# A change to a kernel

A Trainium2 kernel in raw Bass. Each change is traced through the code before it is run; then its result is given, and at the end why.

## The inputs

From the reference program:

~~~python
kernel_name = 'mk_seq_postln_d1_jaxref_r4_e1f632'
~~~

The reference program's inputs, by name, type and shape:

~~~text
L0_attn_X: float32 [8, 1024, 256]
L0_attn_W_Q: float32 [256, 256]
L0_attn_W_K: float32 [256, 256]
L0_attn_W_V: float32 [256, 256]
L0_ffn_w_gate: float32 [704, 256]
L0_ffn_w_up: float32 [704, 256]
L0_ffn_w_down: float32 [256, 704]
~~~

## The kernel

This version passes the check below. Parts that the changes do not touch are left out, as marked.

~~~python
from contextlib import ExitStack
import concourse.bass as bass
from concourse import mybir
F32 = mybir.dt.float32
F32R = mybir.dt.float32r
ALU = mybir.AluOpType
ACT = mybir.ActivationFunctionType
AX_X = mybir.AxisListType.X
NB = 8
L = 1024
D = 256
F = 704
P = 128
QB = 16
NT = L // P
TILES = NB * NT
DH = D // P
CW = 512
FC = 6
FP = FC * P
FH = F // 2
LAST = F - (FC - 1) * P
GAMMA = 0.9
EPS = 1e-5
DTW = 2 * L - P
MAGIC = 2.0 ** 22
SUBNORMAL = 1.5
FLOOR = SUBNORMAL * MAGIC
TIES_DOWN = 1.0 + 2.0 ** -22
MIN_SCALE = 1e-12
LAG = 6
OPEN = 3
WARM = 34
WARM_KEYS = (12, 16)
WARM_VALUES = 5
BLOCKS = 5
LAST_TILE = TILES - 1
R2_BEHIND = 3
SMOOTH = LAST_TILE - 2
FIRST_CROSSING, LAST_CROSSING = 2, LAST_TILE - 1
QUADS = 4
QUAD = P // QUADS
SPLIT = (384, 320)
SPLIT_AT = (0, 384)
PARTS = 3
PART = (240, 240, 224)
PART_AT = (0, 240, 480)
def half_of(b):
    return (b + 1) % 2
def live(i):
    return 0 <= i < TILES
def crosses(i):
    return FIRST_CROSSING <= i <= LAST_CROSSING
def crossing(i):
    return i - FIRST_CROSSING + 1
def wait(eng, sem, value):
    if value > 0:
        eng.wait_ge(sem, value)
def rotation(s):
    b, j = divmod(s, NT)
    if j == 0 and b < NB:
        return 0, 2 * b + 1
    if b < NB - 1 and j in (2, 4, 6):
        return {2: (1, 2 * b + 2), 4: (0, 2 * b + 2), 6: (1, 2 * b + 3)}[j]
    return None
def rotation_count(which, c):
    return 4 * (c // 2) + 2 * (c % 2) + (1 - which) - 3
def values_chunk(s):
    b, j = divmod(s, NT)
    return {3: 2 * b + 2, 7: 2 * b + 3}.get(j) if b < NB - 1 else None
def split_chunk(s):
    b, j = divmod(s, NT)
    return {1: 2 * b + 2, 5: 2 * b + 3}.get(j) if b < NB - 1 else None
def rotation_is_urgent(s):
    return s % NT == NT - 1
def build(nc, x, xt, wq, wk, wv, wg, wu, wd, decay, rope, ident_in, out):
# ... lines 77 to 79 left out
    with ExitStack() as ctx:
        def sb(name, shape, dt=F32):
            return ctx.enter_context(nc.sbuf_tensor(name, shape, dt))
        def sb_before(name, shape):
            with nc.sbuf_tensor(name, shape, F32) as t:
                return t
        def ps(name, shape):
            return ctx.enter_context(nc.psum_tensor(name, shape, F32))
        def sem(name):
            return ctx.enter_context(nc.semaphore(name))
# ... lines 90 to 92 left out
        wgu_l = sb("wgu_l", [P, DH, 2, F], F32R)
        wd_h = sb("wd_h", [P, FC, D], F32R)
        wd_l = sb("wd_l", [P, FC, D], F32R)
        w_first = sb_before("first_gate_up", [P, 2, 2, 2 * D])
# ... lines 97 to 142 left out
        parking = nc.dram_tensor("parking", [2, 2, P, CW], F32, kind="Internal").ap()
        ps_s = ps("ps_s", [P, 2, CW])
        ps_t = ps("ps_t", [P, 2, 4, P])
        ps_g = ps("ps_g", [P, 2, CW])
        ps_oy = ps("ps_oy", [P, 2, CW])
        ps_o = ps_oy[:, 0]
        ps_y = ps_oy[:, 1]
        r1 = ps_o[:, 0:D]
        r1_scratch = ps_o[:, D:2 * D]
# ... lines 152 to 235 left out
        r2_done = sem("r2_done")
        y2_done = sem("y2_done")
# ... lines 238 to 277 left out
        def landed_half(g):
            return landing[:, g, :].rearrange("p (a n i) -> p a n i", a=QUADS, n=NT // 2)
        def keys_by_quad(t):
            return t.rearrange("p n (a i) -> p a n i", a=QUADS)
        def half_of_keys(g):
            return slice(g * NT // 2, (g + 1) * NT // 2)
        def last_probs_at(g):
            return ps_s[:, g].rearrange("p (n q) -> p n q", n=NT // 2)
        def x_magnitude_at(i):
            if i == LAST_TILE:
                return ps_o[:, D:2 * D]
            return ps_s[:, 0, 0:D] if i == LAST_TILE - 1 else ps_y[:, D:2 * D]
        def xqt_at(i):
            return x_magnitude_at(i).rearrange("p (h n) -> p h n", h=DH)
        def gate_up_at(i, r):
            bank = ps_s[:, 1] if r == 2 and i == LAST_TILE - 1 else ps_g[:, r % 2]
            return bank[:, 0:2 * PART[r]].rearrange("p (g n) -> p g n", g=2)
        def last_gate_up_at(r):
            return (ps_g, ps_s)[r][:, :, 0:SPLIT[r]]
        def part(r):
            return slice(PART_AT[r], PART_AT[r] + PART[r])
        last_y = ps_g[:, 1, 0:D]
        last_out = rot_b[:, 0, 0:D]
        last_moments = (rot_b[:, 1, 0:6], rot_b[:, 1, 8:14])
# ... lines 302 to 307 left out
        last_h = [h[:, LAST_TILE % 2, SPLIT_AT[r]:SPLIT_AT[r] + SPLIT[r]] for r in range(2)]
        last_he = (ps_o[:, 0:SPLIT[0]], ps_g[:, 0, 0:SPLIT[1]])
        last_ht_h = xt_h[:].rearrange("p a n -> p (a n)")[:, 0:FP].rearrange("p (c n) -> p c n", c=FC)
        last_ht_l = xt_l[:].rearrange("p a n -> p (a n)")[:, 0:FP].rearrange("p (c n) -> p c n", c=FC)
# ... lines 312 to 316 left out
        ps_t_pair = ps_t[:].rearrange("p a b n -> p a (b n)")
        first_bank = (ps_g[:], ps_s[:], ps_t_pair)
        first_cos = (rot_a[:], h[:, :, 0:CW], prob[:].rearrange("p (a n) -> p a n", a=2))
        first_sin = (rot_b[:], ps_s[:], ps_t_pair)
        first_table = (rope_first[:, 2:4], rope_first[:, 0:2], rope_t[:, 2:4])
        first_v_bank = (ps_g[:], ps_t_pair)
        minus_ident = ht_h[:, 0, :]
        warm = ht_h[:, 1:3, :].rearrange("p a n -> p (a n)")
        def first_turned(t, r, a):
            if r == 1:
                return t[:, 0, a]
            at = half_of(0) * (DH * L) + a * L + (CW if r == 2 else 0)
            return t[:, at:at + CW]
        WG = FC + 3
        w_units = "p (u n) -> p u n"
        w_scale_buffers = (r2, yout, xv, hsc, r2)
        def w_values(m):
            if m == 2:
                return w_last[:]
            return w_first[:, m] if m < 2 else w_down[:, :, (m - 3) * FH:(m - 2) * FH]
        def w_magnitude(m):
            return ps_oy[:, :, 0:CW if m < 3 else FH]
        def w_scale(m, which):
            n = (CW if m < 3 else FH) // QB
            t = w_scale_buffers[m][:]
            if m == 3:
                t = t.rearrange("p a n -> p (a n)")
            return t[:, which * 2 * n:(which + 1) * 2 * n]
        def w_max(m):
            n = 2 * (CW if m < 3 else FH) // QB
            return ps_oy[:, 0, 0:n] if m == 2 else ps_t_pair[:, m % 3, 0:n]
        def w_blocks(t):
            return t.rearrange("p u (n k) -> p u n k", k=QB)
        def w_spread(m, which):
            n = (CW if m < 3 else FH) // QB
            return w_scale(m, which).rearrange(w_units, u=2).unsqueeze(3).to_broadcast([P, 2, n, QB])
        def w_bank(g):
            return ps_g[:, g % 2].rearrange("p (a n) -> p a n", a=4)
        @block.sync
        def _(sp):
            def load_gate_up(m):
                for g, w in enumerate((wg, wu)):
                    sp.dma_start(w_values(m)[:, :, g * D:(g + 1) * D],
                                 w[2 * m * P:2 * (m + 1) * P, :].rearrange("(u p) d -> p u d", p=P))\
                        .then_inc(w_arrived[m], 16)
            def load_last_gate_up():
                for g, w in enumerate((wg, wu)):
                    sp.dma_start(w_values(2)[:, 0, g * D:(g + 1) * D], w[4 * P:5 * P, :]).then_inc(w_arrived[2], 16)
                    sp.dma_start(w_values(2)[0:LAST, 1, g * D:(g + 1) * D], w[5 * P:F, :]).then_inc(w_arrived[2], 16)
            def load_projection(n):
                sp.dma_start(first_w[n].rearrange("p (a n) -> p a n", a=DH),
                             (wk, wq, wv)[n].rearrange("(a p) n -> p a n", p=P)).then_inc(wqkv_arrived[n], 16)
# ... lines 369 to 380 left out
            def load_residual(i):
                if live(i):
                    wait(sp, r1_done, i)
                    sp.dma_start(xres[:], x_tiles[i]).then_inc(xres_in, 16)
# ... lines 385 to 393 left out
            def load_rope(s):
                b, j = divmod(s, NT)
                if j in (1, 5) and b < NB - 1:
                    sp.wait_ge(rotmul_done, 8 * b + (2 if j == 1 else 6))
                    sp.dma_start(rope_t[:], rope[j // 4]).then_inc(rope_in, 16)
            def store(i):
                if live(i):
                    wait(sp, y2_done, i + 1)
                    sp.dma_start(out_tiles[i], yout[:]).then_inc(out_stored, 16)
            def park(i, g):
                if crosses(i):
                    sp.wait_ge(turned_done[g], crossing(i))
                    wait(sp, landed[g], 16 * QUADS * (crossing(i) - 2))
                    sp.dma_start(parking[i % 2, g], turned[:, g, :]).then_inc(parked[g], 16)
# ... lines 408 to 506 left out
        def _(pe):
            def product(dst, terms, last_inc, start=True, stop=True):
                n = len(terms)
                for i, (a_h, a_l, b_h, b_l) in enumerate(terms):
                    pe.matmul(dst, a_h, b_h, start=(start and i == 0), stop=False)
                    pe.matmul(dst, a_h, b_l, start=False, stop=False)
                    mm = pe.matmul(dst, a_l, b_h, start=False, stop=(stop and i == n - 1))
                if last_inc is not None:
                    mm.then_inc(last_inc, 1)
            def transposes(dst, sources, done):
                for i, src in enumerate(sources):
                    r = src.shape[0]
                    mm = pe.transpose(dst[:, i, 0:r], src, ident[0:r, 0:r])
                mm.then_inc(done, 1)
            def project(which, bank, xs, done):
                for m in range(2):
                    cols = slice(which * D + m * P, which * D + (m + 1) * P)
                    product(bank[:, m, :],
                            [(wqkv_h[:, a, cols], wqkv_l[:, a, cols], xs[0][:, a, :], xs[1][:, a, :])
                             for a in range(DH)], done if m == 1 else None)
            def values(bank, xs, done):
                for n in range(4):
                    rows = slice(n * P, (n + 1) * P)
                    product(bank[:, n // 2, (n % 2) * D:(n % 2 + 1) * D],
                            [(xs[0][:, a, rows], xs[1][:, a, rows], wqkv_h[:, a, 2 * D:], wqkv_l[:, a, 2 * D:])
                             for a in range(DH)], done if n % 2 else None)
            def first_values(c):
                bank, xs = first_v_bank[c], first_xt[c]
                for n in range(4):
                    rows = slice(n * P, (n + 1) * P)
                    product(bank[:, n // 2, (n % 2) * D:(n % 2 + 1) * D],
                            [(xs[0][:, a, rows], xs[1][:, a, rows], wqkv_h[:, a, 2 * D:], wqkv_l[:, a, 2 * D:])
                             for a in range(DH)], first_p_done[3 + c] if n % 2 else None, start=n % 2 == 0, stop=n % 2 == 1)
            def first_values_rest(c):
# ... lines 541 to 543 left out
                for n in range(2):
                    mm = pe.matmul(first_v_bank[c][:, n, :], minus_ident,
                                   v_h[:, at + 2 * n * D:at + 2 * (n + 1) * D], start=False, stop=True,
                                   skip_group_check=True)
                mm.then_inc(first_vrest_done[c], 1)
            def unread_products(dst, n):
                for _ in range(n):
                    mm = pe.matmul(dst, warm[:, 0:P], warm, start=True, stop=True)
                return mm
            def first_keys():
                bank, xs = first_bank[0], first_xt[0]
# ... lines 555 to 565 left out
                for m in range(2):
                    for a in range(DH):
                        mm = pe.matmul(bank[:, m, :], wqkv_l[:, a, cols[m]], xs[0][:, a, :], start=False,
                                       stop=a == DH - 1)
                mm.then_inc(first_p_done[0], 1)
            def weight_transposes(g):
                if g < FC:
                    pe.wait_ge(wquant_done, g // 2 + 1)
                    r = LAST if g == FC - 1 else P
                    sources = [w_values(g // 2)[0:r, g % 2, n * P:(n + 1) * P] for n in range(4)]
                else:
                    pe.wait_ge(wquant_done, BLOCKS)
                    sources = [w_down[:, u, c * P:(c + 1) * P] for c in (2 * (g - FC), 2 * (g - FC) + 1)
                               for u in range(2)]
                if g < 2:
                    pe.wait_ge(first_vl_done[0], 1)
                else:
                    pe.wait_ge(wtl_done, g - 1)
                if g in (2, 3):
                    pe.wait_ge(rotmul_done, 2)
                transposes(w_bank(g), sources, wt_done)
            def scores(i, kc):
                if live(i):
                    b, j = divmod(i, NT)
                    if i == 0 and kc == 0:
                        pe.wait_ge(first_kql_done[0], 2)
                        pe.wait_ge(first_kql_done[1], 2)
                    if i == 0 and kc == 1:
                        pe.wait_ge(first_kql_done[2], 2)
                    wait(pe, kql_done, 4 * b - (1 - kc) if j < 4 else 4 * b + 1)
                    wait(pe, exp_done, i)
                    def key(t, a):
                        at = half_of(b) * (DH * L) + a * L + kc * CW
                        return t[:, at:at + CW]
                    cols = slice((j % 4) * P, (j % 4 + 1) * P)
                    product(ps_s[:, kc, :],
                            [(q_h[:, j // 4, a, cols], q_l[:, j // 4, a, cols], key(k_h, a), key(k_l, a))
                             for a in range(DH)], s_done if kc == 1 else None)
            def prob_transposes(i, g):
                wait(pe, decayed, 2 * i + g + 1)
                if i == 0:
                    pe.wait_ge(first_vl_done[1], 1)
                else:
                    pe.wait_ge(ptl_done[g], i)
                if i == LAST_TILE:
                    wait(pe, exp_done, TILES)
                transposes(last_probs_at(g) if i == LAST_TILE else ps_t[:, g],
                           [prob[:, n * P:(n + 1) * P] for n in range(4 * g, 4 * g + 4)], pt_done)
            def over_keys(i, tiles):
                def val(t, n):
                    at = half_of(i // NT) * (NT * D) + n * D
                    return t[:, at:at + D]
                return [(pt_h[:, n, :], pt_l[:, n, :], val(v_h, n), val(v_l, n)) for n in tiles]
            def values_product_first(i):
                if live(i):
                    wait(pe, ptl_done[0], i + 1)
                    wait(pe, vl_done, 2 * (i // NT))
                    wait(pe, x1_done, i)
                    if i == 0:
                        pe.wait_ge(first_vl_done[0], 1)
                        pe.wait_ge(wgrid_done, BLOCKS)
                    product(ps_o[:, 0:D], over_keys(i, range(NT // 2)), o_first_done, stop=False)
            def values_product_second(i):
                if live(i):
                    wait(pe, ptl_done[1], i + 1)
                    product(ps_o[:, 0:D], over_keys(i, range(NT // 2, NT)), o_done, start=False)
            def x1_transposes(i):
                if live(i):
                    wait(pe, xq_done, i + 1)
                    transposes(xqt_at(i), [xv[:, a * P:(a + 1) * P] for a in range(DH)], xqt_done)
            def gate_up(i, r):
                if live(i):
                    wait(pe, xqtl_done, i + 1)
                    if r == 2 and i == LAST_TILE - 1:
                        wait(pe, ptl_done[1], TILES)
                    elif r == 2:
                        wait(pe, h_done, PARTS * i + 1)
                    else:
                        wait(pe, h_done, PARTS * i)
                    if i == 0:
                        pe.wait_ge(wtl_done, FC)
                    product(gate_up_at(i, r),
                            [(xqt_h[:, a, :], xqt_l[:, a, :], wgu_h[:, a, :, part(r)], wgu_l[:, a, :, part(r)])
                             for a in range(DH)], gu_done)
            def h_transposes(i, g):
                if live(i):
                    wait(pe, hq_done, 2 * i + g + 1)
                    h_row = h[:, i % 2, :]
                    transposes(ps_t[:, g], [h_row[:, n * P:(n + 1) * P] for n in range(4)] if g == 0 else
                               [h_row[:, 4 * P:5 * P], h_last[:]], ht_done)
            def down(i):
                if live(i):
                    wait(pe, htl_done, 2 * i + 2)
                    wait(pe, r2_done, i)
                    if i + 1 < LAST_TILE - 1:
                        wait(pe, xqtl_done, i + 2)
                    if i == 0:
                        pe.wait_ge(wtl_done, WG)
                    product(ps_y[:, 0:D], [(ht_h[:, n, :], ht_l[:, n, :], wd_h[:, n, :], wd_l[:, n, :])
                                           for n in range(FC - 1)], None, stop=False)
                    pe.matmul(ps_y[:, 0:D], ht_h[:, FC - 1, :], wd_h[:, FC - 1, :], start=False, stop=False)
                    mm = pe.matmul(ps_y[:, 0:D], ht_h[:, FC - 1, :], wd_l[:, FC - 1, :], start=False, stop=True)
                    if i == LAST_TILE - 3:
                        mm = unused_products(ps_y[:, D:2 * D], 18)
                    mm.then_inc(y_done, 1)
            def unused_products(dst, n):
                for _ in range(n):
                    mm = pe.matmul(dst, wd_h[:, 0, 0:P], wd_h[:, 1, :], start=True, stop=True)
                return mm
            def last_gate_up(r):
                wait(pe, xqtl_done, TILES)
                wait(pe, h_done, PARTS * LAST_TILE - 1 + r)
                for g in range(2):
                    cols = slice(SPLIT_AT[r], SPLIT_AT[r] + SPLIT[r])
                    product(last_gate_up_at(r)[:, g],
                            [(xqt_h[:, a, :], xqt_l[:, a, :], wgu_h[:, a, g, cols], wgu_l[:, a, g, cols])
                             for a in range(DH)], last_gu_done if g == 1 else None)
            def last_h_transposes(r):
                pe.wait_ge(last_hq_done, r + 1)
                wait(pe, htl_done, 2 * LAST_TILE)
                if r == 1:
                    pe.wait_ge(last_hcopy_done, 1)
                h_row = h[:, LAST_TILE % 2, :]
                transposes(ps_t[:, r], [h_last[:] if n == FC - 1 else h_row[:, n * P:(n + 1) * P]
                                        for n in range(3 * r, 3 * r + 3)], last_ht_done)
            def last_down(r):
                pe.wait_ge(last_htl_done, r + 1)
                if r == 0:
                    product(last_y, [(last_ht_h[:, n, :], last_ht_l[:, n, :], wd_h[:, n, :], wd_l[:, n, :])
                                     for n in range(3)], None, stop=False)
                else:
                    product(last_y, [(last_ht_h[:, n, :], last_ht_l[:, n, :], wd_h[:, n, :], wd_l[:, n, :])
                                     for n in range(3, FC - 1)], None, start=False, stop=False)
                    pe.matmul(last_y, last_ht_h[:, FC - 1, :], wd_h[:, FC - 1, :], start=False, stop=False)
                    pe.matmul(last_y, last_ht_h[:, FC - 1, :], wd_l[:, FC - 1, :], start=False, stop=True)\
                        .then_inc(last_y_done, 1)
            def project_next(which, c):
                if c == 1:
                    pe.wait_ge(first_xl_done[1], 1)
                else:
                    pe.wait_ge(xtl_done, c - 1)
                project(which, ps_g, (xt_h, xt_l), k_done if which else q_done)
            def values_next(c):
                pe.wait_ge(xtl_done, c - 1)
                values(ps_g, (xt_h, xt_l), v_done)
            pe.wait_ge(warm_set, 1)
            unread_products(ps_s[:, 0, 0:D], WARM)
            first_keys()
            pe.wait_ge(wqkvl_done, 2)
            project(0, first_bank[1], first_xt[0], first_p_done[1])
            unread_products(ps_t_pair[:, 1, 0:D], WARM_KEYS[0]).then_inc(unread_done, 1)
            pe.wait_ge(first_mul_done[0], 2)
            unread_products(ps_g[:, 0, 0:D], WARM_KEYS[1])
            pe.wait_ge(first_xl_done[1], 1)
            pe.wait_ge(wscale_done, 2)
            project(1, first_bank[2], first_xt[1], first_p_done[2])
            pe.wait_ge(wqkvl_done, 3)
            pe.wait_ge(first_mul_done[0], 2)
            first_values(0)
            pe.wait_ge(first_rot_done[1], 2)
            unread_products(ps_s[:, 0, 0:D], WARM_VALUES)
            first_values_rest(0)
            unread_products(ps_s[:, 0, 0:D], WARM_VALUES)
            pe.wait_ge(ident_arrived, 16)
            weight_transposes(0)
            scores(0, 0)
            weight_transposes(1)
            pe.wait_ge(first_rot_done[2], 2)
            pe.wait_ge(wscale_done, BLOCKS)
            first_values(1)
            scores(0, 1)
            first_values_rest(1)
            pe.wait_ge(wtl_done, 2)
            project_next(0, 1)
            scores(1, 0)
            scores(1, 1)
            weight_transposes(2)
            weight_transposes(3)
            prob_transposes(0, 0)
            prob_transposes(0, 1)
            weight_transposes(4)
            weight_transposes(5)
            values_product_first(0)
            values_product_second(0)
            weight_transposes(6)
            scores(2, 0)
            weight_transposes(7)
            weight_transposes(8)
            scores(2, 1)
            prob_transposes(1, 0)
            prob_transposes(1, 1)
            pe.wait_ge(wtl_done, WG)
            project_next(1, 2)
            def step(s):
                now, one, two, three, four, five, six = (s - lag for lag in range(7))
                j = s % NT
                rot, c_v = rotation(s), values_chunk(s)
                def projection():
                    wait(pe, h_done, PARTS * (four + 1))
                    if s == OPEN:
                        pe.wait_ge(rotmul_done, 4)
                    if rot is not None:
                        project_next(*rot)
                    if c_v is not None:
                        values_next(c_v)
                def projected():
                    if rot is not None:
                        pe.wait_ge(rotmul_done, 2 * rotation_count(*rot) + 2)
                    if c_v is not None:
                        pe.wait_ge(vl_done, c_v - 1)
# ... lines 776 to 841 left out
                    gate_up(three, 1)
                    gate_up(three, 2)
                elif j == 4:
                    scores(now, 0)
                    down(five)
                    projection()
                    scores(now, 1)
                    values_product_first(two)
                    x1_transposes(three)
                    values_product_second(two)
                    projected()
                    gate_up(three, 0)
                    gate_up(three, 1)
                    h_transposes(four, 0)
                    h_transposes(four, 1)
                    gate_up(three, 2)
                elif j == 5:
                    scores(now, 0)
                    down(five)
                    values_product_first(two)
                    values_product_second(two)
                    x1_transposes(three)
                    scores(now, 1)
                    projected()
                    gate_up(three, 0)
                    gate_up(three, 1)
                    h_transposes(four, 0)
                    h_transposes(four, 1)
                    gate_up(three, 2)
                elif j == 6:
                    scores(now, 0)
                    down(five)
                    projection()
                    scores(now, 1)
                    values_product_first(two)
                    x1_transposes(three)
                    values_product_second(two)
                    projected()
                    gate_up(three, 0)
                    gate_up(three, 1)
                    h_transposes(four, 0)
                    h_transposes(four, 1)
                    gate_up(three, 2)
                else:
                    scores(now, 0)
                    scores(now, 1)
                    down(five)
                    projection()
                    values_product_first(two)
                    x1_transposes(three)
                    values_product_second(two)
                    projected()
                    gate_up(three, 0)
                    gate_up(three, 1)
                    h_transposes(four, 0)
                    h_transposes(four, 1)
                    gate_up(three, 2)
            for s in range(OPEN, LAST_TILE):
                step(s)
            last = LAST_TILE
            scores(last, 0)
            down(last - 5)
            values_product_first(last - 2)
            scores(last, 1)
            x1_transposes(last - 3)
            values_product_second(last - 2)
            gate_up(last - 3, 0)
            gate_up(last - 3, 1)
            h_transposes(last - 4, 0)
            h_transposes(last - 4, 1)
            gate_up(last - 3, 2)
            down(last - 4)
            values_product_first(last - 1)
            values_product_second(last - 1)
            x1_transposes(last - 2)
            prob_transposes(last, 0)
            prob_transposes(last, 1)
            gate_up(last - 2, 0)
            gate_up(last - 2, 1)
            gate_up(last - 2, 2)
            h_transposes(last - 3, 0)
            h_transposes(last - 3, 1)
            values_product_first(last)
            values_product_second(last)
            x1_transposes(last - 1)
            down(last - 3)
            gate_up(last - 1, 0)
            gate_up(last - 1, 1)
            gate_up(last - 1, 2)
            h_transposes(last - 2, 0)
            h_transposes(last - 2, 1)
            x1_transposes(last)
            last_gate_up(0)
            last_gate_up(1)
            down(last - 2)
            h_transposes(last - 1, 0)
            h_transposes(last - 1, 1)
            pe.wait_ge(last_h_done, 1)
            down(last - 1)
            unused_products(ps_g[:, 1, D:2 * D], 18)
            last_h_transposes(0)
            last_h_transposes(1)
            last_down(0)
            last_down(1)
        @block.scalar
        def _(act):
            def first_weight_high(n):
                act.wait_ge(wqkv_arrived[n], 16)
                act.copy(wqkv_h[:, :, first_w_at[n]], first_w[n].rearrange("p (a n) -> p a n", a=DH))\
                    .then_inc(wqkvh_done, 1)
            def first_x_high(c):
                act.wait_ge(first_x_arrived[c], 32 if c == 0 else 16)
                nc.scalar.copy(first_xt[c][0], first_x[c]).then_inc(first_xh_done[c], 1)
            def first_rotated_high(r, a):
                act.wait_ge(first_rot_done[r], a + 1)
                nc.scalar.copy(first_turned(q_h if r == 1 else k_h, r, a), first_cos[r][:, a, :])\
                    .then_inc(first_kqh_done[r], 1)
            def first_values_high(c):
                act.wait_ge(first_p_done[3 + c], 2)
                at = half_of(0) * (NT * D) + c * 4 * D
                nc.scalar.copy(v_h[:, at:at + 4 * D], first_v_bank[c].rearrange("p a n -> p (a n)"))\
                    .then_inc(first_vh_done[c], 1)
            def first_values_low(c):
                act.wait_ge(first_vrest_done[c], 1)
                at = half_of(0) * (NT * D) + c * 4 * D
                nc.scalar.copy(v_l[:, at:at + 4 * D], first_v_bank[c].rearrange("p a n -> p (a n)"))\
                    .then_inc(first_vl_done[c], 1)
            def set_minus_ident():
                act.wait_ge(ident_arrived, 16)
                nc.scalar.mul(minus_ident, ident[:], -1.0).then_inc(minus_ident_set, 1)
            def weight_magnitude(m):
                act.wait_ge(wn_done, m + 1)
                wait(act, wgrid_done, m)
                if m == 1:
                    act.wait_ge(wscale_done, 3)
                nc.scalar.activation(w_magnitude(m), w_values(m), ACT.Abs, scale=MAGIC).then_inc(wabs_done, 1)
            def weight_high(g):
                act.wait_ge(wt_done, g + 1)
                if g < FC:
                    r = LAST if g == FC - 1 else P
                    dst = wgu_h[:, :, :, g * P:g * P + r].rearrange("p a g n -> p g a n")
                    src = w_bank(g).rearrange("p (g a) n -> p g a n", g=2)[:, :, :, 0:r]
                else:
                    m = g - FC
                    dst = wd_h[:, 2 * m:2 * m + 2, :].rearrange("p c (a n) -> p c a n", a=2)
                    src = w_bank(g).rearrange("p (c a) n -> p c a n", c=2)
                nc.scalar.copy(dst, src).then_inc(wth_done, 1)
            def new_x_high(c):
                act.wait_ge(q_done, c - 1)
                if c == 2:
                    act.wait_ge(first_p_done[4], 2)
                act.wait_ge(xin_in, 16 * (c - 1))
                nc.scalar.copy(xt_h[:], xin[:]).then_inc(xth_done, 1)
            def rotated_high(which, c):
                b = (c - 1) // 2
                wait(act, rot_done, 2 * rotation_count(which, c) + 2)
                wait(act, s_done, NT * b + (4 if which == 0 and c % 2 == 0 else 0))
                if which:
                    for a in range(DH):
                        at = half_of(c // 2) * (DH * L) + a * L + (c % 2) * CW
                        ins = nc.scalar.copy(k_h[:, at:at + CW], rot_a[:, a, :])
                else:
                    ins = nc.scalar.copy(q_h[:, c % 2], rot_a[:])
                ins.then_inc(kqh_done, 1)
            def new_values_high(c, i):
                wait(act, o_done, NT * (c // 2 - 1))
                wait(act, v_done, 2 * (c - 2) + i + 1)
                at = half_of(c // 2) * (NT * D) + ((c % 2) * 4 + 2 * i) * D
                nc.scalar.copy(v_h[:, at:at + 2 * D], ps_g[:, i, :]).then_inc(vh_done, 1)
            def tanh(i, r):
                if live(i):
                    wait(act, gu_done, PARTS * i + r + 1)
                    wait(act, h_done, PARTS * (i - 1) + r + 1)
                    if i == 0:
                        act.wait_ge(wqkvl_done, 3)
                    nc.scalar.activation(th[:, part(r)], gate_up_at(i, r)[:, 0], ACT.Tanh if i < SMOOTH else ACT.Silu,
                                         scale=0.5 if i < SMOOTH else 1.0).then_inc(tanh_done, 1)
            def probs_high(i, g):
                wait(act, (o_first_done, o_done)[g], i)
                n = i if i < FIRST_CROSSING else FIRST_CROSSING
                wait(act, pt_done, 2 * n + g + 1)
                nc.scalar.copy(pt_h[:, half_of_keys(g), :], last_probs_at(g) if i == LAST_TILE else ps_t[:, g])\
                    .then_inc(pth_done[g], 1)
            def landed_high(i, g):
                if crosses(i):
                    act.wait_ge(landed[g], 16 * QUADS * crossing(i))
                    wait(act, (o_first_done, o_done)[g], i)
                    nc.scalar.copy(keys_by_quad(pt_h[:, half_of_keys(g), :]), landed_half(g)).then_inc(pth_done[g], 1)
            def landed_copied(i):
                if crosses(i):
                    act.wait_ge(landed[1], 16 * QUADS * crossing(i))
                    wait(act, ptl_done[1], i)
                    wait(act, htl_done, 2 * (i - 3) + 2)
                    nc.scalar.copy(keys_by_quad(ps_t[:, 1]), landed_half(1)).then_inc(copied, 1)
            def x_magnitude(i):
                if live(i):
                    wait(act, xn_done, i + 1)
                    if i == LAST_TILE:
# ... lines 1040 to 1047 left out
            def h_magnitude(i):
                if live(i):
                    wait(act, hn_done, i + 1)
                    wait(act, htl_done, 2 * i)
                    if crosses(i + 2):
                        wait(act, ptl_done[1], i + 3)
                    nc.scalar.activation(he, h[:, i % 2, 0:F], ACT.Abs, scale=MAGIC).then_inc(habs_done, 1)
            def x1_high(i):
                if live(i):
                    wait(act, xqt_done, i + 1)
                    wait(act, gu_done, PARTS * i)
                    nc.scalar.copy(xqt_h[:], xqt_at(i)).then_inc(xqth_done, 1)
# ... lines 1060 to 1073 left out
            def r1_mean(i):
                if live(i):
                    wait(act, r1_done, i + 1)
                    wait(act, x1_done, i)
                    nc.scalar.activation(r1_scratch, r1, ACT.Identity, scale=-1.0 / D,
                                         accum_out=nm[:, 0:1]).then_inc(nm1_done, 1)
            def r1_squares(i):
                if live(i):
                    wait(act, nm1_done, i + 1)
                    wait(act, ve_done, i)
                    nc.scalar.activation(r1_scratch, r1, ACT.Square, bias=nm[:, 0:1],
                                         accum_out=sq[:, 0:1]).then_inc(sq1_done, 1)
            def first_norm(i):
                if live(i):
                    wait(act, nb_done, i + 1)
                    wait(act, r2_done, i - 3)
                    nc.scalar.activation(x1[:, i % 4, :], r1, ACT.Identity, bias=nb[:, 0:1],
                                         scale=rs[:, 0:1]).then_inc(x1_done, 1)
            def r2_mean(i):
                if live(i):
                    wait(act, r2_done, i + 1)
                    wait(act, nb_done, i + R2_BEHIND if i else 0)
                    nc.scalar.activation(x1[:, i % 4, :], r2[:], ACT.Identity, scale=-1.0 / D,
                                         accum_out=nm[:, 1:2]).then_inc(nm2_done, 1)
            def r2_squares(i):
                if live(i):
                    wait(act, nm2_done, i + 1)
                    nc.scalar.activation(x1[:, i % 4, :], r2[:], ACT.Square, bias=nm[:, 1:2],
                                         accum_out=sq[:, 1:2]).then_inc(sq2_done, 1)
            def output(i):
                if live(i):
                    wait(act, sq2_done, i + 1)
                    wait(act, nb_done, i + 1 + R2_BEHIND)
                    wait(act, out_stored, 16 * i)
                    nc.scalar.activation(yout[:], r2[:], ACT.Identity, bias=nb[:, 1:2],
                                         scale=rs[:, 1:2]).then_inc(y2_done, 1)
            def h_high(i, g):
                if live(i):
                    wait(act, y_done, i)
                    wait(act, ht_done, 2 * i + g + 1)
                    lo, hi = ((0, 4), (4, FC))[g]
                    nc.scalar.copy(ht_h[:, lo:hi, :], ps_t[:, g, 0:hi - lo]).then_inc(hth_done, 1)
            def last_tanh(r):
                act.wait_ge(last_gu_done, r + 1)
                nc.scalar.activation(last_th[r], last_gate_up_at(r)[:, 0], ACT.Silu)\
                    .then_inc(last_tanh_done, 1)
            def last_h_magnitude(r):
                act.wait_ge(last_hn_done, r + 1)
                if r == 0:
                    wait(act, xqtl_done, TILES)
                else:
                    act.wait_ge(last_h_done, 1)
                nc.scalar.activation(last_he[r], last_h[r], ACT.Abs, scale=MAGIC).then_inc(last_habs_done, 1)
            def last_h_high(r):
                act.wait_ge(last_ht_done, r + 1)
                nc.scalar.copy(last_ht_h[:, 3 * r:3 * r + 3, :], ps_t[:, r, 0:3]).then_inc(last_hth_done, 1)
# ... lines 1130 to 1431 left out
        def _(dve):
            tt = nc.vector.tensor_tensor
            stt = nc.vector.scalar_tensor_tensor
            def blocks(t):
                return t.rearrange("p (n k) -> p n k", k=QB)
            def first_weight_low(n):
                dve.wait_ge(wqkvh_done, n + 1)
                tt(wqkv_l[:, :, first_w_at[n]], first_w[n].rearrange("p (a n) -> p a n", a=DH),
                   wqkv_h[:, :, first_w_at[n]].bitcast(F32), ALU.subtract).then_inc(wqkvl_done, 1)
            def first_x_low():
                dve.wait_ge(first_xh_done[0], 1)
                tt(first_xt[0][1], first_x[0], first_xt[0][0].bitcast(F32), ALU.subtract)\
                    .then_inc(first_xl_done[0], 1)
# ... lines 1445 to 1455 left out
            def first_turn(r, a):
                dve.wait_ge(first_mul_done[r], 2)
                tt(first_cos[r][:, a, :], first_cos[r][:, a, :], first_sin[r][:, 1 - a, :],
                   ALU.add if a else ALU.subtract).then_inc(first_rot_done[r], 1)
            def weight_max(m):
# ... lines 1461 to 1470 left out
                nc.vector.tensor_reduce(w_max(m).rearrange(w_units, u=2), w_blocks(w_values(m)), AX_X, ALU.max,
                                        apply_absolute_value=True).then_inc(wmax_done, 1)
            def weight_scales(m):
                dve.wait_ge(wmax_done, m + 1)
                nc.vector.tensor_scalar(w_scale(m, 1), w_max(m), TIES_DOWN / 6.0, MIN_SCALE, ALU.mult, ALU.max)
                nc.vector.tensor_scalar(w_scale(m, 0), w_max(m), 1.0 / (6.0 * TIES_DOWN), MIN_SCALE / TIES_DOWN,
                                        ALU.mult, ALU.max).then_inc(wscale_done, 1)
            def weight_reciprocals(m):
                dve.wait_ge(wscale_done, m + 1)
                nc.vector.reciprocal(w_scale(m, 1), w_scale(m, 1)).then_inc(winv_done, 1)
            def weight_shift(m):
                dve.wait_ge(wabs_done, m + 1)
                stt(out=w_values(m), in0=w_magnitude(m), scalar=FLOOR, in1=w_values(m), op0=ALU.max,
                    op1=ALU.add).then_inc(wshift_done, 1)
            def weight_grid(m):
                dve.wait_ge(wshift_done, m + 1)
                stt(out=w_values(m), in0=w_magnitude(m), scalar=FLOOR, in1=w_values(m), op0=ALU.max,
                    op1=ALU.subtract).then_inc(wgrid_done, 1)
            def weight_low(g):
                dve.wait_ge(wth_done, g + 1)
                if g < FC:
                    r = LAST if g == FC - 1 else P
                    dst = wgu_l[:, :, :, g * P:g * P + r].rearrange("p a g n -> p g a n")
                    hi = wgu_h[:, :, :, g * P:g * P + r].rearrange("p a g n -> p g a n")
                    src = w_bank(g).rearrange("p (g a) n -> p g a n", g=2)[:, :, :, 0:r]
                else:
                    m = g - FC
                    dst = wd_l[:, 2 * m:2 * m + 2, :].rearrange("p c (a n) -> p c a n", a=2)
                    hi = wd_h[:, 2 * m:2 * m + 2, :].rearrange("p c (a n) -> p c a n", a=2)
                    src = w_bank(g).rearrange("p (c a) n -> p c a n", c=2)
                tt(dst, src, hi.bitcast(F32), ALU.subtract).then_inc(wtl_done, 1)
            def rot_mul(which, c, i):
                n = rotation_count(which, c)
# ... lines 1504 to 1509 left out
                tab = rope_t[:, 2 * which + i, :].unsqueeze(1).to_broadcast([P, 2, CW])
                tt((rot_a, rot_b)[i][:], ps_g[:], tab, ALU.mult).then_inc(rotmul_done, 1)
            def v_low(c, i):
                wait(dve, vh_done, 2 * (c - 2) + i + 1)
                at = half_of(c // 2) * (NT * D) + ((c % 2) * 4 + 2 * i) * D
                ins = tt(v_l[:, at:at + 2 * D], ps_g[:, i, :], v_h[:, at:at + 2 * D].bitcast(F32), ALU.subtract)
                if i == 1:
                    ins.then_inc(vl_done, 1)
            def block_max(src, sc, done):
                nc.vector.tensor_reduce(sc[:, 2, :], blocks(src), AX_X, ALU.max,
                                        apply_absolute_value=True).then_inc(done, 1)
            def block_scales(sc, done, which=0):
                nc.vector.tensor_scalar(sc[:, 0, :], sc[:, 2, :], TIES_DOWN / 6.0, MIN_SCALE * TIES_DOWN, ALU.mult,
                                        ALU.max, accum_out=unread[:, which:which + 1]).then_inc(done, 1)
            def reciprocals(sc, done):
                nc.vector.reciprocal(sc[:, 1, :], sc[:, 0, :]).then_inc(done, 1)
            def gated(i, r):
                if live(i) and i < SMOOTH:
                    wait(dve, tanh_done, PARTS * i + r + 1)
                    stt(out=th[:, part(r)], in0=th[:, part(r)], scalar=1.0, in1=gate_up_at(i, r)[:, 0],
                        op0=ALU.add, op1=ALU.mult).then_inc(silu_done, 1)
# ... lines 1531 to 1544 left out
            def h_max(i):
                if live(i):
                    wait(dve, h_done, PARTS * (i + 1))
                    wait(dve, hq_done, 2 * i)
                    if i == 0:
                        dve.wait_ge(wquant_done, BLOCKS)
                    block_max(h[:, i % 2, 0:F], hsc, hmax_done)
            def h_scales(i):
                if live(i):
                    wait(dve, hmax_done, i + 1)
                    block_scales(hsc, hscale_done)
            def h_reciprocals(i):
                if live(i):
                    wait(dve, hscale_done, i + 1)
                    reciprocals(hsc, hinv_done)
            def h_shift(i):
                if live(i):
                    hv = h[:, i % 2, 0:F]
                    wait(dve, habs_done, i + 1)
                    stt(out=hv, in0=he, scalar=FLOOR, in1=hv, op0=ALU.max, op1=ALU.add).then_inc(hshift_done, 1)
            def h_grid(i):
                if live(i):
                    hv = h[:, i % 2, 0:F]
                    wait(dve, hshift_done, i + 1)
                    stt(out=hv, in0=he, scalar=FLOOR, in1=hv, op0=ALU.max, op1=ALU.subtract).then_inc(hgrid_done, 1)
# ... lines 1570 to 1579 left out
            def probs_low(i, g):
                dve.wait_ge(pth_done[g], i + 1)
                keys = half_of_keys(g)
                tt(pt_l[:, keys, :], last_probs_at(g) if i == LAST_TILE else ps_t[:, g],
                   pt_h[:, keys, :].bitcast(F32), ALU.subtract).then_inc(ptl_done[g], 1)
            def turn(i, g):
                if crosses(i):
                    dve.wait_ge(decayed, 2 * i + g + 1)
                    wait(dve, parked[g], 16 * (crossing(i) - 1))
                    nc.vector.transpose(turned[:, g, :].rearrange("p (c n q) -> p n c q", c=QUADS, n=NT // 2),
                                        prob[:, g * CW:(g + 1) * CW]).then_inc(turned_done[g], 1)
# ... lines 1591 to 1598 left out
            def x_shift(i):
                if live(i):
                    wait(dve, xabs_done, i + 1)
                    stt(out=xv[:], in0=x_magnitude_at(i), scalar=FLOOR, in1=xv[:], op0=ALU.max,
                        op1=ALU.add).then_inc(xshift_done, 1)
            def x_grid(i):
                if live(i):
                    wait(dve, xshift_done, i + 1)
                    stt(out=xv[:], in0=x_magnitude_at(i), scalar=FLOOR, in1=xv[:], op0=ALU.max, op1=ALU.subtract)\
                        .then_inc(xgrid_done, 1)
            def xqt_low(i):
                if live(i):
                    wait(dve, xqth_done, i + 1)
                    tt(xqt_l[:], xqt_at(i), xqt_h[:].bitcast(F32), ALU.subtract).then_inc(xqtl_done, 1)
            def row_inverse(i):
                if live(i):
                    if i < OPEN or i == LAST_TILE:
                        wait(dve, r1_done, i)
                    wait(dve, exp_done, i + 1)
                    nc.vector.reciprocal(rinv[:], esum[:, i % 2:i % 2 + 1]).then_inc(rinv_done, 1)
            def row_max(i):
                if live(i):
                    wait(dve, s_done, i + 1)
                    wait(dve, exp_done, i - 1)
                    nc.vector.tensor_reduce(nmax[:, i % 2:i % 2 + 1], ps_s[:].rearrange("p a n -> p (a n)"), AX_X,
                                            ALU.max, negate=True).then_inc(max_done, 1)
            def first_residual(i):
                if live(i):
                    wait(dve, rinv_done, i + 1)
                    wait(dve, xres_in, 16 * (i + 1))
                    wait(dve, o_done, i + 1)
                    stt(out=r1, in0=r1, scalar=rinv[:, 0:1], in1=xres[:],
                        op0=ALU.mult, op1=ALU.add).then_inc(r1_done, 1)
            def second_residual(i):
                if live(i):
                    wait(dve, y_done, i + 1)
                    wait(dve, y2_done, i)
                    tt(r2[:], ps_y[:, 0:D], x1[:, i % 4, :], ALU.add).then_inc(r2_done, 1)
            def x_max(i):
                if live(i):
                    wait(dve, x1_done, i + 1)
                    wait(dve, xq_done, i)
                    block_max(x1[:, i % 4, :], xsc, xmax_done)
            def x_scales(i):
                if live(i):
                    wait(dve, xmax_done, i + 1)
                    block_scales(xsc, xscale_done, 1)
            def x_reciprocals(i):
                if live(i):
                    wait(dve, xscale_done, i + 1)
                    reciprocals(xsc, xinv_done)
            def last_moments_of(n, src, done):
                dve.wait_ge(done[0], done[1])
                nc.vector.bn_stats(last_moments[n], src).then_inc(last_stats_done, 1)
                dve.wait_ge(last_stats_done, n + 1)
                nc.vector.bn_aggr(last_mean[n], last_moments[n]).then_inc(last_mean_done, 1)
            def last_first_norm():
                dve.wait_ge(last_rs_done, 1)
                nc.vector.tensor_scalar(x1[:, LAST_TILE % 4, :], r1, last_mean[0][:, 0:1], last_rs[0],
                                        ALU.subtract, ALU.mult).then_inc(x1_done, 1)
            def last_silu(r):
                gu = last_gate_up_at(r)
                dve.wait_ge(last_tanh_done, r + 1)
                wait(dve, ht_done, 2 * (LAST_TILE - 1))
                tt(last_h[r], last_th[r], gu[:, 1], ALU.mult).then_inc(last_h_done, 1)
            def last_h_scales(r):
                dve.wait_ge(last_h_done, r + 1)
                block_max(last_h[r], last_scales[r], last_hmax_done)
                dve.wait_ge(last_hmax_done, r + 1)
                block_scales(last_scales[r], last_hscale_done)
                dve.wait_ge(last_hscale_done, r + 1)
                reciprocals(last_scales[r], last_hinv_done)
# ... lines 1671 to 1686 left out
            def last_second_residual():
                dve.wait_ge(last_y_done, 1)
                wait(dve, y2_done, LAST_TILE)
                tt(r2[:], last_y, x1[:, LAST_TILE % 4, :], ALU.add).then_inc(last_r2_done, 1)
            def last_output():
                dve.wait_ge(last_rs_done, 2)
                nc.vector.tensor_scalar(last_out, r2[:], last_mean[1][:, 0:1], last_rs[1],
                                        ALU.subtract, ALU.mult).then_inc(last_out_done, 1)
# ... lines 1695 to 2120 left out
        def _(pool):
            tt = nc.gpsimd.tensor_tensor
            def blocks(t):
                return t.rearrange("p (n k) -> p n k", k=QB)
            def first_x_low():
                pool.wait_ge(first_xh_done[1], 1)
                tt(first_xt[1][1], first_x[1], first_xt[1][0].bitcast(F32), ALU.subtract)\
                    .then_inc(first_xl_done[1], 1)
            def first_turn(a):
                pool.wait_ge(first_mul_done[0], 2)
                tt(first_cos[0][:, a, :], first_cos[0][:, a, :], first_sin[0][:, 1 - a, :],
                   ALU.add if a else ALU.subtract).then_inc(first_rot_done[0], 1)
            def first_rotated_low(r, a):
                pool.wait_ge(first_kqh_done[r], a + 1)
                tt(first_turned(q_l if r == 1 else k_l, r, a), first_cos[r][:, a, :],
                   first_turned(q_h if r == 1 else k_h, r, a).bitcast(F32), ALU.subtract)\
                    .then_inc(first_kql_done[r], 1)
            def weight_units(m):
                pool.wait_ge(winv_done, m + 1)
                v = w_values(m)
                tt(w_blocks(v), w_blocks(v), w_spread(m, 1), ALU.mult).then_inc(wn_done, 1)
            def weight_values(m):
# ... lines 2143 to 2150 left out
                tt(w_blocks(v), w_blocks(v), w_spread(m, 0), ALU.mult).then_inc(wquant_done, 1)
            def times_scale(dst, src, sc, which, first=0):
                n, at = src.shape[1] // QB, first // QB
                return tt(blocks(dst), blocks(src), sc[:, which, at:at + n].unsqueeze(2).to_broadcast([P, n, QB]),
                          ALU.mult)
            def doubled(src, sc):
                twice = [P, 2, LAST // QB, QB]
                return tt(h_last[:].rearrange("p (u n k) -> p u n k", u=2, k=QB),
                          blocks(src).unsqueeze(1).to_broadcast(twice),
                          sc.unsqueeze(1).unsqueeze(3).to_broadcast(twice), ALU.mult)
            def rotate(which, c, a):
                wait(pool, rotmul_done, 2 * rotation_count(which, c) + 2)
                tt(rot_a[:, a, :], rot_a[:, a, :], rot_b[:, 1 - a, :], ALU.add if a else ALU.subtract)\
                    .then_inc(rot_done, 1)
# ... lines 2165 to 2173 left out
            def new_x_low(c):
                wait(pool, xth_done, c - 1)
                tt(xt_l[:], xin[:], xt_h[:].bitcast(F32), ALU.subtract).then_inc(xtl_done, 1)
            def h_units(i):
                if live(i):
                    hv = h[:, i % 2, 0:F]
                    wait(pool, hinv_done, i + 1)
                    times_scale(hv, hv, hsc, 1).then_inc(hn_done, 1)
# ... lines 2182 to 2191 left out
            def x_quantised(i):
                if live(i):
                    wait(pool, xgrid_done, i + 1)
                    times_scale(xv[:], xv[:], xsc, 0).then_inc(xq_done, 1)
# ... lines 2196 to 2202 left out
            def norm_columns(i):
                return slice(0 if live(i) and i < LAST_TILE else 1, 2 if live(i - R2_BEHIND) else 1)
# ... lines 2205 to 2220 left out
            def norm_shift(i):
                if i >= 0:
                    at = norm_columns(i)
                    wait(pool, rs_done, i + 1)
                    tt(nb[:, at], nm[:, at], rs[:, at], ALU.mult).then_inc(nb_done, 1)
# ... lines 2226 to 2232 left out
            def decay_half(i, g):
                if live(i):
                    wait(pool, exp_done, i + 1)
                    lo = L - P - P * (i % NT) + g * CW
                    keys = slice(g * CW, (g + 1) * CW)
                    tt(prob[:, keys], prob[:, keys], decay_t[:, lo:lo + CW], ALU.mult).then_inc(decayed, 1)
            def last_inverse(n):
                pool.wait_ge(last_mean_done, n + 1)
                nc.gpsimd.tensor_scalar(last_ve[n], last_mean[n][:, 1:2], 1.0, EPS, ALU.mult, ALU.add)                    .then_inc(last_ve_done, 1)
                pool.wait_ge(last_ve_done, n + 1)
                tt(last_rs[n], last_ve[n], mhalf[:, 0:1], ALU.pow).then_inc(last_rs_done, 1)
            def last_h_units(r):
                pool.wait_ge(last_hinv_done, r + 1)
                times_scale(last_h[r], last_h[r], last_scales[r], 1).then_inc(last_hn_done, 1)
# ... lines 2247 to 2484 left out
    return decay, np.ascontiguousarray(rope), np.eye(P, dtype=f)
def kernel(L0_attn_X, L0_attn_W_Q, L0_attn_W_K, L0_attn_W_V, L0_ffn_w_gate, L0_ffn_w_up, L0_ffn_w_down):
# ... lines 2487 to 2489 left out
    def even_then_odd(w):
        w = np.asarray(w)
        return np.ascontiguousarray(np.concatenate([w[:, 0::2], w[:, 1::2]], axis=1))
# ... lines 2493 to 2507 left out
    args = [nc.dram_tensor(n, a.shape, mybir.dt.from_np(a.dtype), kind="ExternalInput").ap()
            for n, a in arrays.items()]
    out = nc.dram_tensor("out", arrays["x"].shape, F32, kind="ExternalOutput").ap()
# ... lines 2511 to 2514 left out
~~~

## The check

Each version is built for the chip and then run in the instruction-level simulator with its race detector on. The run must end, and the outputs must be finite and agree with the reference within bounds. A version can fail by a data race, a semaphore race, a deadlock, NaN or inf, wrong values, a read of memory that it has not written, or a refusal by the build. The simulator fills memory that was never written with NaN and refuses most reads of bytes that still belong to an earlier tile.

## Change 1, to the kernel above

~~~diff
--- before.py
+++ after.py
@@ -665,13 +665,10 @@
                                            for n in range(FC - 1)], None, stop=False)
                     pe.matmul(ps_y[:, 0:D], ht_h[:, FC - 1, :], wd_h[:, FC - 1, :], start=False, stop=False)
                     mm = pe.matmul(ps_y[:, 0:D], ht_h[:, FC - 1, :], wd_l[:, FC - 1, :], start=False, stop=True)
-                    if i == LAST_TILE - 3:
-                        mm = unused_products(ps_y[:, D:2 * D], 18)
                     mm.then_inc(y_done, 1)
-            def unused_products(dst, n):
+            def unused_products(n):
                 for _ in range(n):
-                    mm = pe.matmul(dst, wd_h[:, 0, 0:P], wd_h[:, 1, :], start=True, stop=True)
-                return mm
+                    pe.matmul(ps_y[:, D:2 * D], wd_h[:, 0, 0:P], wd_h[:, 1, :], start=True, stop=True)
             def last_gate_up(r):
                 wait(pe, xqtl_done, TILES)
                 wait(pe, h_done, PARTS * LAST_TILE - 1 + r)
@@ -934,11 +931,12 @@
             last_gate_up(0)
             last_gate_up(1)
             down(last - 2)
+            unused_products(14)
             h_transposes(last - 1, 0)
             h_transposes(last - 1, 1)
             pe.wait_ge(last_h_done, 1)
+            unused_products(12)
             down(last - 1)
-            unused_products(ps_g[:, 1, D:2 * D], 18)
             last_h_transposes(0)
             last_h_transposes(1)
             last_down(0)
~~~

### Trace

1. The diff, hunk by hunk.
 - `down(i)`: for `i == LAST_TILE - 3` the 18 extra matmuls into `ps_y[:, D:2 * D]` go. They sat before `mm.then_inc(y_done, 1)`, so `mm` is now always the real last matmul.
 - `unused_products(n)`: the destination is fixed at `ps_y[:, D:2 * D]`, which is bank 1 of `ps_oy`; nothing is returned and no semaphore is touched.
 - Tail: 14 products after `down(last - 2)`, and 12 after `pe.wait_ge(last_h_done, 1)` and before `down(last - 1)`. The 18 into `ps_g[:, 1, D:2 * D]` after `down(last - 1)` go.

2. Numbers. TILES = 8 * 8 = 64, so LAST_TILE = `last` = 63. The affected calls are down(60), down(61) and down(62). One bank is 512 fp32: `ps_y[:, 0:D]` is columns 0..255 and the new target columns 256..511 of the same 2 KiB bank, on all 128 partitions and hence all four quadrants.

3. Removal in down(60). Does any wait lose its increment? `y_done` still rises by one per call, to 61 here, and `second_residual(60)` waits for 61. The increment remains on the final matmul of the sum. Closed by `mm.then_inc(y_done, 1)`.

4. Removal of the `ps_g` products. They carried no increment. `last_down(0)` opens `last_y` with start=True through `product(..., stop=False)`, so it needs nothing from them. Closed.

5. Operands of the added matmuls. `wd_h[:, 0, 0:P]` is a 128x128 stationary operand and `wd_h[:, 1, :]` a moving one of 256 columns, both F32R; the output is 256 fp32 within one bank. `wd_h` was filled by `weight_high`, and down(0) waited `wtl_done >= WG`. Legal and written.

6. Does start=True damage a sum? The Trainium skill's PSUM page states that `first_mm` clears has_written bits over the bank, not data. down(61)'s group is complete when the 14 begin, so its columns 0..255 keep their values. The 12 come before down(62), whose first product has start=True itself. No partial sum is open in that bank. Values are safe on this count.

7. Do the new writes hit live data in columns 256..511? `x_magnitude_at(i)` uses `ps_y[:, D:2 * D]` for i up to 61; 62 uses `ps_s[:, 0]` and 63 uses `ps_o`. The last reader is `xqt_low(61)`, counted by `xqtl_done` = 62, and `gate_up(61, 0)` waits for that value earlier in the PE queue. Closed for the bytes.

8. Who reads the same bank while the 14 run? down(61) ends by raising `y_done` to 62. `second_residual(61)` on the Vector engine has `wait(dve, y_done, i + 1)`, i.e. 62, then `tt(r2[:], ps_y[:, 0:D], x1[:, i % 4, :], ALU.add)` and raises `r2_done` to 62. On PE the very next instruction after the matmul that raises `y_done` is the first of the 14, with no wait between. Its writes can proceed as soon as the Vector engine is released to read.

9. Could some earlier PE wait already imply `r2_done >= 62`? It cannot: that read needs `y_done` = 62, which only down(61) supplies, so nothing before the 14 can follow it. Nor can the read follow the 14: they increment nothing and its released value is reached before them. A later PE wait, `wait(pe, r2_done, i)` in down(62), asks for 62, but it stands behind both sets. Thus the 14 writes and the read are unordered on every schedule. The columns differ, but the PSUM page says a TensorE write and a VectorE read of one bank and quadrant at once collide even at disjoint columns.

10. The old code for contrast: in down(60) the 18 products stood before the increment, so `second_residual(60)` could start only after them; the old final set lay in bank 1 of `ps_g`, whose `last_silu(0)` read was covered by `last_h_done >= 1`. The change removes both protections.

11. The 12 products. `last_silu(0)` increments `last_h_done` after waits on `last_tanh_done` and `ht_done` 124. Neither names `r2_done`. Whether the Vector queue places `second_residual(61)` before `last_silu(0)` is in left-out lines, so this set is left open; step 9 does not depend on it. After the 12, down(62) waits for `r2_done` 62 as before, so no deadlock comes in.

12. Weighing. Counts, operands, accumulated data and waits hold. The fault is the PSUM bank conflict between the 14 products after down(61) and the read in `second_residual(61)`, certain as a missing order; whether the cycles actually overlap depends on timing. The forecast is a data race reported at that bank.

Verdict before the run: it fails with a data race (chance of passing: 8 in 100).

### Result

The version failed with a data race.

~~~text
PsumBankConflict: PSUM bank conflict (core 0): DVE READ(ps_oy) and the earlier PE WRITE(ps_oy) both use PSUM bank 7, partitions 0-31, and nothing orders them: the earlier instruction is PE instruction #5934 and engine DVE is only synchronized with PE instructions through #5920.
Prior Instruction I-8905 :  PE Matmult out=[dt.float32@ps_oy_set+768:[[1024, 128], [1, 256]]] in=[dt.float32r@wd_h_set+256:[[1536, 128], [1, 256]], dt.float32r@wd_h_set:[[1536, 128], [1, 128]]] start_tensor_calc=True stop_tensor_calc=True tile_size=(128, 128) tile_position=(0, 0) 
Current Instruction I-17406 : DVE TensorTensor wait:S[y2_done]>=61 out=[dt.float32@r2_set:[[256, 128], [1, 256]]] in=[dt.float32@ps_oy_set+512:[[1024, 128], [1, 256]], dt.float32@x1_set+256:[[1024, 128], [1, 256]]] op=AluOpType.add  update:S[r2_done]++1
~~~

## Trying a fix

Step 9 found this. The DVE line's read at `ps_oy_set+512` is `second_residual(61)`; PE #5934 at `+768` is one of the 14, past #5920. They belong before `down(61)`'s increment of `y_done`. Step 11's 12 products have the same gap and need `r2_done` at 62.

~~~diff
--- before.py
+++ after.py
@@ -666,8 +666,11 @@
                     pe.matmul(ps_y[:, 0:D], ht_h[:, FC - 1, :], wd_h[:, FC - 1, :], start=False, stop=False)
                     mm = pe.matmul(ps_y[:, 0:D], ht_h[:, FC - 1, :], wd_l[:, FC - 1, :], start=False, stop=True)
+                    if i == LAST_TILE - 2:
+                        mm = unused_products(14)
                     mm.then_inc(y_done, 1)
             def unused_products(n):
                 for _ in range(n):
-                    pe.matmul(ps_y[:, D:2 * D], wd_h[:, 0, 0:P], wd_h[:, 1, :], start=True, stop=True)
+                    mm = pe.matmul(ps_y[:, D:2 * D], wd_h[:, 0, 0:P], wd_h[:, 1, :], start=True, stop=True)
+                return mm
             def last_gate_up(r):
                 wait(pe, xqtl_done, TILES)
@@ -932,8 +935,8 @@
             last_gate_up(1)
             down(last - 2)
-            unused_products(14)
             h_transposes(last - 1, 0)
             h_transposes(last - 1, 1)
             pe.wait_ge(last_h_done, 1)
+            pe.wait_ge(r2_done, last - 1)
             unused_products(12)
             down(last - 1)
~~~

The 14 matmuls now precede the single increment that releases `second_residual(61)`, and the 12 follow its `r2_done` of 62. The `y_done` counts stay the same. The earlier wait adds no deadlock: `down(62)` already asked for 62, with no PE work but the 12 products in between. The finished sum keeps its data. A left-out reader of bank 7 is the small remaining risk. Chance of passing: 93 in 100.

The patched version passed the check.

The run confirms that the patched version passes in the simulator; it was not run on a chip. The patch cures the reported conflict. It holds `second_residual(61)`, which awaits `y_done` 62, until the 14 products are done. No run left out only the wait before the 12, so the try's statement that they have the same gap and need `r2_done` at 62 is not proven. After `last_h_done` 1 the 12 might instead use `ps_g[:, 1, D:2 * D]`; that rests on left-out lines not using that bank.

## Why change 1 failed

The Trainium skill's PSUM page gives the rule: TensorE and VectorE must not use one bank and quadrant at once, even at disjoint columns. Before the change, `down(60)` raised `y_done` only after its filler, and the later filler used bank 1 of `ps_g` behind `last_h_done` 1. A chip would be harmed where the accesses overlap: the page reports status 1004 and wrong reads. Not run.

The trace in hindsight. The forecast was right. Steps 8 and 9 decided it. Step 9 goes further than the printed code in "Nor can the read follow the 14" and "on every schedule": an earlier wait in the DVE queue for a later PE increment would also order the read, and that queue is left out. The message settles it, since DVE is synchronized with PE only through #5920.

Step 10 is loose in "The change removes both protections": `pe.wait_ge(last_h_done, 1)` still stands, and the 12 products still follow it. It covers the `last_silu(0)` read of bank 1 of `ps_g`; the printed lines do not show that it covers the read of the new destination's bank, and the 14 stand before it.

Step 7's closing of the bytes looks only at `x_magnitude_at`; where `he` lies is not printed. Step 11 left the 12 products open because the DVE queue order is left out. Neither the message nor the passing run settles them: the patched version puts `pe.wait_ge(r2_done, last - 1)` in front, which orders them after the read whichever way that queue runs.

To carry over. When filler matmuls are moved behind a semaphore increment, check which engine that increment releases and whether it then reads or writes the filler's PSUM bank in the same quadrant, even at other columns, with no other wait that orders the two.
